# A change to a kernel

A Trainium2 kernel in raw Bass. Each change is traced through the code before it is run; then its result is given, and at the end why.

## The inputs

From the reference program:

~~~python
kernel_name = 'mk_gnn_resnorm_d1_gnn_r32_19520d'
_drawn_inputs = setup_inputs
def setup_inputs(seed: int=0):
    np.random.seed(seed)
    _w = jnp.asarray
    def _rec_inputs():
        import jax
        import jax.numpy as jnp
        _gk = jax.random.key(seed)
        x = -0.0008691 + 1 * jax.random.normal(jax.random.fold_in(_gk, 1), (3125, 64), jnp.float32)
        _s = jax.random.randint(jax.random.fold_in(_gk, 2), (25000,), 0, 3125, jnp.int32)
        _d = jax.random.randint(jax.random.fold_in(_gk, 3), (25000,), 0, 3125, jnp.int32)
        _loop = jnp.arange(3125, dtype=jnp.int32)
        src = jnp.concatenate([_s, _d, _loop])
        dst = jnp.concatenate([_d, _s, _loop])
        _o = jnp.argsort(dst, stable=True)
        src = src[_o]
        dst = dst[_o]
        edge_attr_8 = -0.000153872 + 1.00011 * jax.random.normal(jax.random.fold_in(_gk, 12), (53125, 8), jnp.float32)
        return (x, src, dst, edge_attr_8)
    x, src, dst, edge_attr_8 = _rec_inputs()
    def _L0_gnn_setup():
        import jax, jax.numpy as jnp
        import numpy as np
        N_NODES = 625
        N_EDGES = 31250
        C = 64
        H = 64
        N_BASIS = 8
        key = jax.random.key(seed)
        ks = jax.random.split(key, 10)
        def glorot(k, shape):
            fan_in, fan_out = (shape[0], shape[1])
            lim = np.sqrt(6.0 / (fan_in + fan_out)).astype(np.float32)
            return jax.random.uniform(k, shape, jnp.float32, -lim, lim)
        return {'p': jax.random.normal(ks[0], (N_NODES, C), jnp.float32), 'idx_i': jax.random.randint(ks[1], (N_EDGES,), 0, N_NODES), 'idx_j': jax.random.randint(ks[2], (N_EDGES,), 0, N_NODES), 'basis': jax.random.normal(ks[3], (N_EDGES, N_BASIS), jnp.float32), 'pp_W': glorot(ks[4], (C, C)), 'pp_b': jnp.zeros((C,), jnp.float32), 'pi_W1': glorot(ks[5], (2 * C, H)), 'pi_b1': jnp.zeros((H,), jnp.float32), 'pi_W2': glorot(ks[6], (H, H * N_BASIS)), 'ii_W': glorot(ks[7], (H, C)), 'ii_b': jnp.zeros((C,), jnp.float32)}
    _L0_gnn_all = _L0_gnn_setup()
    _L0_gnn_in = {k: v for k, v in _L0_gnn_all.items() if k in ('pp_W', 'pp_b', 'pi_W1', 'pi_b1', 'pi_W2', 'ii_W', 'ii_b')}
    del _L0_gnn_all
    return {'x': x, 'src': src, 'dst': dst, 'edge_attr_8': edge_attr_8, 'L0_gnn_pp_W': _L0_gnn_in['pp_W'], 'L0_gnn_pp_b': _L0_gnn_in['pp_b'], 'L0_gnn_pi_W1': _L0_gnn_in['pi_W1'], 'L0_gnn_pi_b1': _L0_gnn_in['pi_b1'], 'L0_gnn_pi_W2': _L0_gnn_in['pi_W2'], 'L0_gnn_ii_W': _L0_gnn_in['ii_W'], 'L0_gnn_ii_b': _L0_gnn_in['ii_b']}
def setup_inputs(seed=0):
    import zlib
    import numpy as np
    out = dict(_drawn_inputs(seed))
    spreads = {'L0_gnn_pp_b': (0.0, 0.1), 'L0_gnn_pi_b1': (0.0, 0.1), 'L0_gnn_ii_b': (0.0, 0.1)}
    factors = {}
    for name, (base, spread) in spreads.items():
        noise = np.random.default_rng([zlib.crc32(name.encode()), seed]).standard_normal(out[name].shape)
        drawn = base * np.exp(spread * noise) if base else spread * noise
        out[name] = jnp.asarray(drawn.astype(out[name].dtype))
    for name, factor in factors.items():
        out[name] = (out[name] * factor).astype(out[name].dtype)
    return out
~~~

## The kernel

This version passes the check below. Lines that stand in the diff are not repeated here, as marked.

~~~python
import concourse.bass as bass
from concourse import mybir
from contextlib import ExitStack
F32 = mybir.dt.float32
F16 = mybir.dt.float16
BF16 = mybir.dt.bfloat16
I32 = mybir.dt.int32
U32 = mybir.dt.uint32
ALU = mybir.AluOpType
ACT = mybir.ActivationFunctionType
AX = mybir.AxisListType
def gnn_residual_norm_kernel(nc, x, src, dst, basis, pp_w, pp_b, pi_w1, pi_b1, pi_w2, ii_w, ii_b, out):
    P = 128
    N, C = x.shape
    E = src.shape[0]
    NB = basis.shape[1]
    H = ii_w.shape[0]
# ... lines 18 to 24 stand in the diff
    HALF = (N + 1) // 2 + 1
# ... lines 26 to 34 stand in the diff
    with ctx:
        def sb(name, shape, dt=F32):
            return ctx.enter_context(nc.sbuf_tensor(name, shape, dt))
        def sem(name):
            return ctx.enter_context(nc.semaphore(name))
        bank = [ctx.enter_context(nc.psum_tensor(f"bank{i}", [P, 512], F32)) for i in range(8)]
        sums_ps = bank[0:4]
        hv_ps = bank[4:6]
# ... lines 43 to 49 stand in the diff
        ppb_col = sb("ppb_col", [P, 1])
        w2_sb = sb("w2_sb", [H, H * NB])
        iiw_sb = sb("iiw_sb", [H, C])
# ... lines 53 to 61 stand in the diff
        v_parts = sb("v_parts", [P, 2, NB * C], F16)
        zeros = sb("zeros", [P, 512], BF16)
        src_f = sb("src_f", [P, TILES])
        upper = sb("upper", [P, TILES])
        place = sb("place", [P, TILES, 3])
        stage = sb("stage", [P, 2, 2, TG], I32)
        rows = sb("rows", [P, 2, 2, TG, H])
        basis_g = sb("basis_g", [P, 2, TG, NB])
        place_g = sb("place_g", [P, 2, TG, 3])
        h_sb = sb("h_sb", [P, 2, TG, H])
        h_parts = sb("h_parts", [P, 2, TG, 2, H], F16)
        h_turned = sb("h_turned", [P, 2, TG, P], F16)
        prod = sb("prod", [P, 2, TG, NB + 1, C])
        z_sb = sb("z_sb", [P, 2, TG, C])
        msg = sb("msg", [P, 2, TG, C])
# ... lines 77 to 90 stand in the diff
        s_x = sem("s_x")
        s_w = sem("s_w")
        s_w2 = sem("s_w2")
        s_pre = sem("s_pre")
# ... lines 95 to 100 stand in the diff
        s_th = sem("s_th")
        s_ab = sem("s_ab")
        s_abc = sem("s_abc")
        s_w2t = sem("s_w2t")
        s_w2c = sem("s_w2c")
        s_v = sem("s_v")
        s_vc = sem("s_vc")
        s_tables = sem("s_tables")
        staged = sem("staged")
        pool_turns = sem("pool_turns")
        gathered = [sem("gathered0"), sem("gathered1")]
        h_added = sem("h_added")
        h_high = sem("h_high")
        h_ready = sem("h_ready")
        h_transposed = sem("h_transposed")
        h_copied = sem("h_copied")
        hv_ready = sem("hv_ready")
        act_products = sem("act_products")
        dve_products = sem("dve_products")
        z_ready = sem("z_ready")
        activated = sem("activated")
        placed = sem("placed")
        rest_ready = sem("rest_ready")
        parts_ready = sem("parts_ready")
        onehot_ready = sem("onehot_ready")
        scattered = sem("scattered")
        sums_done = sem("sums_done")
# ... lines 128 to 135 stand in the diff
        y_rstd = sem("y_rstd")
        normed = sem("normed")
        stored = sem("stored")
# ... lines 139 to 172 stand in the diff
            pool.wait_ge(s_ident, 1)
            pool.affine_select(out=ident[:, :], in_=ident[:, :], compare_op=ALU.not_equal, fill=1.0,
                               base=0, pattern=[[-1, P]], channel_multiplier=1).then_inc(s_ident, 1)
            pool.iota(node_i[:, :], pattern=[[1, HALF]], base=0, channel_multiplier=0).then_inc(s_iota, 1)
            def gather(g, slot, first):
                pool.wait_ge(staged, g + 1)
                if not first:
                    pool.wait_ge(h_added, g - 1)
                pool.sem_inc(pool_turns, 1)
                for t in range(TG):
                    for i, table in enumerate((a_table, b_table)):
                        pool.indirect_dma_start(
                            rows[:, slot, i, t, :], None, table[:, :],
                            bass.IndirectOffsetOnAxis(stage[:, slot, i, t:t + 1].bitcast(U32), 0)
                        ).then_inc(gathered[slot], 16)
            pool.wait_ge(s_tables, N_TABLES)
            gather(0, 0, True)
            gather(1, 1, True)
            with pool.Fori(1, GROUPS // 2) as i:
                gather(2 * i, 0, False)
                gather(2 * i + 1, 1, False)
        @block.vector
        def _(dve):
            v = nc.vector
            step = [0]
            def chain(inst):
# ... lines 199 to 205 stand in the diff
            v.memset(index[:, :, EPP:TILES], 0)
            v.memset(basis_sb[:, EPP, :], 0.0).then_inc(s_pre, 1)
# ... lines 208 to 214 stand in the diff
                v.tensor_copy(stage[:, slot, :, :], index[:, :, bass.ds(TG * g, TG)]).then_inc(staged, 1)
            dve.wait_ge(s_index, 16 * 4)
            stage_index(0, 0)
            stage_index(1, 1)
            for b in range(4):
                dve.wait_ge(s_xt, b + 1)
                n = min(512, BLK * P - 512 * b)
                v.tensor_copy(x_turned[:, 512 * b:512 * b + n], bank[b][:, 0:n]).then_inc(s_xc, 1)
            dve.wait_ge(s_w, 16 * 11)
# ... lines 224 to 232 stand in the diff
                          bank[4][0:H, :].rearrange("j (b k) -> j b k", k=H).unsqueeze(2).to_broadcast([H, NB, 2, H])
                          ).then_inc(s_w2c, 1)
            dve.wait_ge(s_v, 1)
            chain(v.tensor_copy(v_f[:, :], bank[5][:, :]))
            chain(v.tensor_copy(v_parts[:, 0, :], v_f[:, :]))
            v.tensor_tensor(v_parts[:, 1, :], v_f[:, :], v_parts[:, 0, :], ALU.subtract).then_inc(s_vc, 1)
            dve.wait_ge(s_iota, 1)
            v.tensor_copy(node_row[:, :], node_i[:, :])
            chain(v.tensor_copy(src_f[:, :], index[:, 0, :]))
            chain(v.tensor_scalar(upper[:, :], src_f[:, :], float(HALF), None, ALU.is_ge))
            for rows_of, cols in ((slice(0, P), slice(0, EPP)), (slice(0, TAIL), slice(EPP, TILES))):
                v.scalar_tensor_tensor(out=place[rows_of, cols, 0], in0=upper[rows_of, cols], scalar=-float(HALF),
                                       in1=src_f[rows_of, cols], op0=ALU.mult, op1=ALU.add)
# ... lines 246 to 251 stand in the diff
                dve.wait_ge(gathered[slot], 2 * TG * 16 * (pair + 1))
                if stage_next:
                    stage_index(g + 2, slot)
                v.tensor_tensor(h_sb[:, slot, :, :], rows[:, slot, 0, :, :], rows[:, slot, 1, :, :],
                                ALU.add).then_inc(h_added, 1)
                v.tensor_copy(basis_g[:, slot, :, :], basis_sb[:, bass.ds(TG * g, TG), :])
                dve.wait_ge(h_added, g + 1)
                v.tensor_copy(h_parts[:, slot, :, 0, :], h_sb[:, slot, :, :]).then_inc(h_high, 1)
                dve.wait_ge(h_high, g + 1)
# ... lines 261 to 273 stand in the diff
                v.tensor_copy(place_g[:, slot, :, :], place[:, bass.ds(TG * g, TG), :]).then_inc(placed, 1)
                dve.wait_ge(placed, g + 1)
                if not first:
                    dve.wait_ge(scattered, TG * (g - 1))
                for t in range(TG):
                    v.tensor_scalar(onehot[:, slot, t, :], node_row[:, :], place_g[:, slot, t, 0:1], None,
                                    ALU.is_equal).then_inc(onehot_ready, 1)
                dve.wait_ge(activated, g + 1)
# ... lines 282 to 338 stand in the diff
            a = nc.scalar
            act.wait_ge(s_pre, 1)
            for h in range(2):
                part = slice(64 * h, 64 * h + 64)
                act.dma_start(w_diag[part, h, :], pp_w[:, :]).then_inc(s_w, 16)
                for tab in range(2):
                    act.dma_start(w1_diag[part, tab, h, :], pi_w1[tab * C:(tab + 1) * C, :]).then_inc(s_w, 16)
                act.dma_start(ppb_col[part, :], pp_b.rearrange("(p o) -> p o", o=1)).then_inc(s_w, 16)
                act.dma_start(b1_row[:, 0, h, :], pi_b1.rearrange("(o c) -> o c", o=1).to_broadcast([P, H])).then_inc(s_w, 16)
            act.dma_start(iiw_sb[:, :], ii_w[:, :]).then_inc(s_w, 16)
            act.dma_start(w2_sb[:, :], pi_w2[:, :]).then_inc(s_w2, 16)
            act.wait_ge(s_w, 16 * 11)
            for b in range(4):
                act.wait_ge(s_p1, b + 1)
# ... lines 353 to 406 stand in the diff
            for b in range(4):
                pe.wait_ge(s_xc, b + 1)
                n = min(512, BLK * P - 512 * b)
                m.matmul(bank[4 + b][:, 0:n], w_diag[:, :, :].rearrange("p h c -> p (h c)"),
                         x_turned[:, 512 * b:512 * b + n], start=True, stop=True).then_inc(s_p1, 1)
            for j in range(BLK):
                pe.wait_ge(s_th, j // 4 + 1)
                last = m.matmul(bank[j // 2][:, (j % 2) * 256:(j % 2 + 1) * 256], p1_turned[:, j * P:(j + 1) * P],
                                w1_diag[:, :, :, :].rearrange("p a h c -> p (a h c)"), start=True, stop=True)
                if j % 2 == 1 or j == BLK - 1:
                    last.then_inc(s_ab, 1)
            pe.wait_ge(s_w2, 16)
            pe.wait_ge(s_abc, (BLK + 1) // 2)
            w2_b = w2_sb[:, :].rearrange("k (j b) -> k b j", b=NB)
            for b in range(NB):
                last = m.transpose(bank[4][0:H, b * H:(b + 1) * H], w2_b[:, b, :], ident[0:H, 0:H])
            last.then_inc(s_w2t, 1)
            pe.wait_ge(s_w2c, 1)
            for b in range(NB):
                last = m.matmul(bank[5][:, b * C:(b + 1) * C], w2_turned[:, b, :, :].rearrange("j d k -> j (d k)"),
                                iiw_sb[:, :], start=True, stop=True)
            last.then_inc(s_v, 1)
            for b in range(4):
                m.matmul(sums_ps[b][:, 0:SB_COLS], zeros[:, 0:P], zeros[:, 0:SB_COLS], start=True, stop=False,
                         skip_group_check=True)
            pe.wait_ge(s_vc, 1)
            def transpose_h(g, slot):
                pe.wait_ge(h_ready, g + 1)
                for t in range(TG):
                    last = m.transpose(turn_ps[slot][:, t * P // 2:(t + 1) * P // 2].bitcast(F16),
                                       h_parts[:, slot, t, :, :].rearrange("p a k -> p (a k)"), ident16[:, :])
                last.then_inc(h_transposed, 1)
# ... lines 439 to 445 stand in the diff
                elif not first:
                    pe.wait_ge(dve_products, g)
                for part in range(2):
# ... lines 449 to 490 stand in the diff
        'L0_gnn_pi_W2', 'L0_gnn_ii_W', 'L0_gnn_ii_b']
def kernel(**inputs):
    import numpy as _np
    import concourse.bacc as _bacc
    from concourse import mybir as _mybir
    from concourse.bass_utils import run_bass_kernel_spmd as _run
    nc = _bacc.Bacc("TRN2", target_bir_lowering=False, num_devices=1)
    arrays, args = {}, []
    for name in _INS:
        a = _np.ascontiguousarray(inputs[name])
        arrays[f"in_{name}_dram"] = a
        args.append(nc.dram_tensor(f"in_{name}_dram", a.shape, _mybir.dt.from_np(a.dtype), kind="ExternalInput").ap())
    shape = inputs['x'].shape
    args.append(nc.dram_tensor("out_0_dram", tuple(shape), _mybir.dt.float32, kind="ExternalOutput").ap())
    gnn_residual_norm_kernel(nc, *args)
    r = _run(nc, [arrays], core_ids=[0])
    return r.results[0]["out_0_dram"]
~~~

## The check

Each version is built for the chip and then run in the instruction-level simulator with its race detector on. The run must end, and the outputs must be finite and agree with the reference within bounds. A version can fail by a data race, a semaphore race, a deadlock, NaN or inf, wrong values, a read of memory that it has not written, or a refusal by the build. The simulator fills memory that was never written with NaN and refuses most reads of bytes that still belong to an earlier tile.

## Change 1, to the kernel above

~~~diff
--- before.py
+++ after.py
@@ -18,7 +18,7 @@
     EPP = E // P
     TAIL = E - P * EPP
     TG = 4
-    TA = 3
+    TA = 4
     TILES = EPP + 1
     GROUPS = TILES // TG
     assert TILES % (2 * TG) == 0 and TAIL <= P and C == H == 64
@@ -26,9 +26,12 @@
     REST = N - HALF
     SB_COLS = HALF // 4
     assert HALF % 4 == 0 and SB_COLS <= 512
-    FULL = HALF // P
-    BLK = FULL + 1
-    HTAIL = (HALF - FULL * P, REST - FULL * P)
+    BLK = -(-HALF // P)
+    FULL = HALF // BLK
+    HTAIL = (HALF - FULL * BLK, REST - FULL * BLK)
+    USED = FULL + 1
+    assert all(0 < n < BLK for n in HTAIL) and 96 <= FULL < P
+    CHUNKS = [(lo, min(lo + 4, BLK)) for lo in range(0, BLK, 4)]
     a_table = nc.dram_tensor("a_table", (N, H), F32, kind="Internal").ap()
     b_table = nc.dram_tensor("b_table", (N, H), F32, kind="Internal").ap()
     ctx = ExitStack()
@@ -43,7 +46,7 @@
         turn_ps = bank[6:8]
         index = sb("index", [P, 2, TILES], I32)
         basis_sb = sb("basis_sb", [P, TILES, NB])
-        x_sb = sb("x_sb", [P, BLK, 2, C])
+        x_sb = sb("x_sb", [P, 2, BLK, C])
         w_diag = sb("w_diag", [P, 2, C])
         w1_diag = sb("w1_diag", [P, 2, 2, H])
         b1_row = sb("b1_row", [P, 2, 2, H])
@@ -53,9 +56,10 @@
         ident = sb("ident", [P, P])
         node_i = sb("node_i", [P, HALF], I32)
         node_row = sb("node_row", [P, HALF], F16)
+        x_pairs = sb("x_pairs", [P, BLK, 2, C])
         x_turned = sb("x_turned", [P, BLK * P])
         p1_turned = sb("p1_turned", [P, BLK * P])
-        ab_sb = sb("ab_sb", [P, BLK, 2, 2, H])
+        ab_sb = sb("ab_sb", [P, 2, 2, BLK, H])
         ident16 = sb("ident16", [P, P], F16)
         w2_turned = sb("w2_turned", [H, NB, 2, H])
         v_f = sb("v_f", [P, NB * C])
@@ -77,14 +81,18 @@
         split = sb("split", [P, 2, TG, 2, C], F16)
         parts = sb("parts", [P, 2, TG, 2, 2, C], F16)
         onehot = sb("onehot", [P, 2, TG, HALF], F16)
-        agg = sb("agg", [P, HALF])
-        y = sb("y", [P, BLK, 2, C])
-        sq = sb("sq", [P, BLK, 2, C])
-        mean = sb("mean", [P, BLK, 2])
-        var = sb("var", [P, BLK, 2])
-        std = sb("std", [P, BLK, 2])
-        rstd = sb("rstd", [P, BLK, 2])
+        agg = sb("agg", [P, USED * BLK])
+        y = sb("y", [P, 2, BLK, C])
+        sq = sb("sq", [P, 2, BLK, C])
+        x_sum = sb("x_sum", [P, 2, BLK])
+        xc = sb("xc", [P, 2, BLK, C])
+        centre = sb("centre", [P, P])
+        mean_of = sb("mean_of", [P, P])
+        var = sb("var", [P, 2, BLK])
+        std = sb("std", [P, 2, BLK])
+        rstd = sb("rstd", [P, 2, BLK])
         eps = sb("eps", [P, 1])
+        root_eps = sb("root_eps", [P, 1])
         s_index = sem("s_index")
         s_basis = sem("s_basis")
         s_iib = sem("s_iib")
@@ -95,6 +103,7 @@
         s_ident = sem("s_ident")
         s_iota = sem("s_iota")
         s_dve = sem("s_dve")
+        s_pairs = sem("s_pairs")
         s_xt = sem("s_xt")
         s_xc = sem("s_xc")
         s_p1 = sem("s_p1")
@@ -128,8 +137,7 @@
         agg_ready = sem("agg_ready")
         agg_turned = sem("agg_turned")
         y_ready = sem("y_ready")
-        y_mean = sem("y_mean")
-        centred = sem("centred")
+        s_centre = sem("s_centre")
         squared = sem("squared")
         y_var = sem("y_var")
         y_std = sem("y_std")
@@ -139,34 +147,36 @@
         block = ctx.enter_context(nc.Block())
         def halves(t):
             for h in range(2):
-                lo = h * HALF
-                yield h, t[lo:lo + FULL * P, :].rearrange("(j p) c -> p j c", p=P), \
-                    t[lo + FULL * P:lo + FULL * P + HTAIL[h], :]
-        N_TABLES = 8 * 16
+                lo, mid = h * HALF, h * HALF + FULL * BLK
+                yield h, t[lo:mid, :].rearrange("(p j) c -> p j c", j=BLK), \
+                    t[mid:mid + HTAIL[h], :].rearrange("(o j) c -> o j c", o=1)
+        def write_table(eng, table, i):
+            for lo, hi in ((0, 4), (4, 8), (8, BLK)):
+                eng.wait_ge(s_abc, (hi + 1) // 2)
+                for h, whole, last in halves(table):
+                    eng.dma_start(whole[:, lo:hi, :], ab_sb[0:FULL, i, h, lo:hi, :]).then_inc(s_tables, 16)
+                    if lo == 0:
+                        eng.dma_start(last, ab_sb[FULL:USED, i, h, 0:HTAIL[h], :]).then_inc(s_tables, 16)
+        N_TABLES = 16 * 16
         @block.sync
         def _(sp):
             sp.wait_ge(s_pre, 1)
             for h, whole, last in halves(x):
-                sp.dma_start(x_sb[:, 0:FULL, h, :], whole).then_inc(s_x, 16)
-                sp.dma_start(x_sb[0:HTAIL[h], FULL, h, :], last).then_inc(s_x, 16)
+                sp.dma_start(x_sb[0:FULL, h, :, :], whole).then_inc(s_x, 16)
+                sp.dma_start(x_sb[FULL:USED, h, 0:HTAIL[h], :], last).then_inc(s_x, 16)
             for i, v in enumerate((src, dst)):
                 sp.dma_start(index[:, i, 0:EPP], v[0:P * EPP].rearrange("(p t) -> p t", t=EPP)).then_inc(s_index, 16)
                 sp.dma_start(index[0:TAIL, i, EPP:TILES], v[P * EPP:E].rearrange("(p t) -> p t", t=1)).then_inc(s_index, 16)
-            sp.wait_ge(s_abc, (BLK + 1) // 2)
-            for h, whole, last in halves(a_table):
-                sp.dma_start(whole, ab_sb[:, 0:FULL, 0, h, :]).then_inc(s_tables, 16)
-                sp.dma_start(last, ab_sb[0:HTAIL[h], FULL, 0, h, :]).then_inc(s_tables, 16)
+            write_table(sp, a_table, 0)
             sp.dma_start(basis_sb[:, 0:EPP, :], basis[0:P * EPP, :].rearrange("(p t) b -> p t b", t=EPP)).then_inc(s_basis, 16)
             sp.dma_start(basis_sb[0:TAIL, EPP, :], basis[P * EPP:E, :]).then_inc(s_basis, 16)
-            for q in range(4):
-                lo, hi = 4 * q, min(4 * q + 4, BLK)
+            for q, (lo, hi) in enumerate(CHUNKS):
                 sp.wait_ge(normed, q + 1)
                 for h, whole, last in halves(out):
-                    if hi <= FULL:
-                        sp.dma_start(whole[:, lo:hi, :], y[:, lo:hi, h, :]).then_inc(stored, 16)
-                    else:
-                        sp.dma_start(last, y[0:HTAIL[h], FULL, h, :]).then_inc(stored, 16)
-            sp.wait_ge(stored, 16 * 8)
+                    sp.dma_start(whole[:, lo:hi, :], y[0:FULL, h, lo:hi, :]).then_inc(stored, 16)
+                    if lo == 0:
+                        sp.dma_start(last, y[FULL:USED, h, 0:HTAIL[h], :]).then_inc(stored, 16)
+            sp.wait_ge(stored, 16 * (2 * len(CHUNKS) + 2))
         @block.gpsimd
         def _(pool):
             pool.memset(ident[:, :], 0.0).then_inc(s_ident, 1)
@@ -199,7 +209,7 @@
                 step[0] += 1
                 inst.then_inc(s_dve, 1)
                 dve.wait_ge(s_dve, step[0])
-            v.memset(x_sb[:, FULL, :, :], 0.0)
+            v.memset(x_sb[96:P, :, :, :], 0.0)
             v.memset(w_diag[:, :, :], 0.0)
             v.memset(w1_diag[:, :, :, :], 0.0)
             v.memset(b1_row[:, :, :, :], 0.0)
@@ -208,7 +218,10 @@
             v.memset(place[:, EPP:TILES, :], 0.0)
             v.memset(zeros[:, :], 0.0)
             v.memset(eps[:, :], 1e-5)
-            v.memset(y[:, FULL, :, :], 0.0)
+            v.memset(agg[:, HALF:USED * BLK], 0.0)
+            dve.wait_ge(s_x, 16 * 4)
+            for lo, hi in CHUNKS:
+                v.tensor_copy(x_pairs[:, lo:hi, :, :].rearrange("p j h c -> p h j c"), x_sb[:, :, lo:hi, :]).then_inc(s_pairs, 1)
             dve.wait_ge(s_ident, 2)
             v.tensor_copy(ident16[:, :], ident[:, :])
             def stage_index(g, slot):
@@ -224,9 +237,9 @@
             for q in range((BLK + 1) // 2):
                 dve.wait_ge(s_ab, q + 1)
                 k = min(2, BLK - 2 * q)
-                v.tensor_tensor(ab_sb[:, 2 * q:2 * q + k, :, :, :].rearrange("p j a h c -> p j (a h c)"),
-                                bank[q][:, 0:k * 256].rearrange("p (j n) -> p j n", n=256),
-                                b1_row[:, :, :, :].rearrange("p a h c -> p (a h c)").unsqueeze(1).to_broadcast([P, k, 256]),
+                v.tensor_tensor(ab_sb[:, :, :, 2 * q:2 * q + k, :].rearrange("p a h j c -> p (a h) j c"),
+                                bank[q][:, 0:k * 256].rearrange("p (j n c) -> p n j c", n=4, c=H),
+                                b1_row[:, :, :, :].rearrange("p a h c -> p (a h) c").unsqueeze(2).to_broadcast([P, 4, k, H]),
                                 ALU.add).then_inc(s_abc, 1)
             dve.wait_ge(s_w2t, 1)
             v.tensor_copy(w2_turned[:, :, :, :],
@@ -246,6 +259,17 @@
                 v.tensor_scalar(place[rows_of, cols, 1], upper[rows_of, cols], -1.0, 1.0, ALU.mult, ALU.add)
                 last = v.tensor_copy(place[rows_of, cols, 2], upper[rows_of, cols])
             chain(last)
+            chain(v.memset(mean_of[:, :], 0.0))
+            for h in range(2):
+                last = v.memset(mean_of[64 * h:64 * h + 64, C * h:C * h + C], 1.0 / C)
+            chain(last)
+            v.tensor_tensor(centre[:, :], ident[:, :], mean_of[:, :], ALU.subtract).then_inc(s_centre, 1)
+            chain(v.tensor_reduce(x_sum[:, :, :], x_sb[:, :, :, :], axis=AX.X, op=ALU.add))
+            chain(v.scalar_tensor_tensor(out=xc[:, :, :, :].rearrange("p h j c -> p (h j) c"),
+                                         in0=x_sum[:, :, :].rearrange("p h j -> p (h j)").unsqueeze(2).to_broadcast([P, 2 * BLK, C]),
+                                         scalar=-1.0 / C, in1=x_sb[:, :, :, :].rearrange("p h j c -> p (h j) c"),
+                                         op0=ALU.mult, op1=ALU.add))
+            chain(v.tensor_scalar(xc[:, :, :, :], xc[:, :, :, :], 2.0, None, ALU.mult))
             dve.wait_ge(s_basis, 16 * 2)
             dve.wait_ge(s_iib, 16 * 2 * TG)
             def take_h(g, pair, slot, stage_next):
@@ -261,13 +285,15 @@
                 v.tensor_tensor(h_parts[:, slot, :, 1, :], h_sb[:, slot, :, :], h_parts[:, slot, :, 0, :],
                                 ALU.subtract).then_inc(h_ready, 1)
             def sum_products(g, slot):
-                dve.wait_ge(hv_ready, TG * (g + 1))
+                if TA < TG:
+                    dve.wait_ge(hv_ready, TG * (g + 1))
                 for t in range(TA, TG):
                     v.tensor_tensor(prod[:, slot, t, 0:NB, :], hv_ps[t % 2][:, :].rearrange("p (b c) -> p b c", c=C),
                                     basis_g[:, slot, t, :].unsqueeze(2).to_broadcast([P, NB, C]),
                                     ALU.mult).then_inc(dve_products, 1)
                 dve.wait_ge(act_products, TA * (g + 1))
-                dve.wait_ge(dve_products, g + 1)
+                if TA < TG:
+                    dve.wait_ge(dve_products, g + 1)
                 v.tensor_reduce(z_sb[:, slot, :, :], prod[:, slot, :, :, :].rearrange("p t b c -> p t c b"),
                                 axis=AX.X, op=ALU.add).then_inc(z_ready, 1)
             def scatter_operands(g, slot, first):
@@ -282,57 +308,45 @@
                 v.tensor_tensor(split[:, slot, :, 1, :], msg[:, slot, :, :], split[:, slot, :, 0, :],
                                 ALU.subtract).then_inc(rest_ready, 1)
                 dve.wait_ge(rest_ready, g + 1)
-                for t in range(TG):
-                    for half in range(2):
-                        last = v.tensor_scalar(parts[:, slot, t, :, half, :], split[:, slot, t, :, :],
-                                               place_g[:, slot, t, 1 + half:2 + half], None, ALU.mult)
+                for part in range(2):
+                    last = v.tensor_tensor(parts[:, slot, :, part, :, :],
+                                           split[:, slot, :, part, :].unsqueeze(2).to_broadcast([P, TG, 2, C]),
+                                           place_g[:, slot, :, 1:3].unsqueeze(3).to_broadcast([P, TG, 2, C]),
+                                           ALU.mult)
                 last.then_inc(parts_ready, 1)
             take_h(0, 0, 0, True)
-            take_h(1, 0, 1, True)
-            sum_products(0, 0)
-            for g in (2, 3):
+            for g in (1, 2, 3):
                 take_h(g, g // 2, g % 2, True)
                 sum_products(g - 1, 1 - g % 2)
-                scatter_operands(g - 2, g % 2, True)
+                scatter_operands(g - 1, 1 - g % 2, g < 3)
             with dve.Fori(2, GROUPS // 2 - 1) as i:
                 for slot in range(2):
                     take_h(2 * i + slot, i, slot, True)
                     sum_products(2 * i + slot - 1, 1 - slot)
-                    scatter_operands(2 * i + slot - 2, slot, False)
+                    scatter_operands(2 * i + slot - 1, 1 - slot, False)
             for g in (GROUPS - 2, GROUPS - 1):
                 take_h(g, g // 2, g % 2, False)
                 sum_products(g - 1, 1 - g % 2)
-                scatter_operands(g - 2, g % 2, False)
+                scatter_operands(g - 1, 1 - g % 2, False)
             sum_products(GROUPS - 1, 1)
-            scatter_operands(GROUPS - 2, 0, False)
             scatter_operands(GROUPS - 1, 1, False)
             for b in (0, 2):
-                dve.wait_ge(sums_done, 1)
+                dve.wait_ge(sums_done, b + 1)
                 v.tensor_copy(agg[:, b * SB_COLS:(b + 1) * SB_COLS], sums_ps[b][:, 0:SB_COLS]).then_inc(agg_ready, 1)
-            for q in range(4):
+            for q, (lo, hi) in enumerate(CHUNKS):
                 dve.wait_ge(agg_turned, q + 1)
-                lo, hi = 4 * q, min(4 * q + 4, BLK)
-                k = hi - lo
-                np_ = P if hi <= FULL else HTAIL[0]
-                blocks = (slice(None), slice(lo, hi))
-                v.scalar_tensor_tensor(out=y[0:np_, lo:hi, :, :].rearrange("p j h c -> p (j h c)"),
-                                       in0=x_sb[0:np_, lo:hi, :, :].rearrange("p j h c -> p (j h c)"), scalar=2.0,
-                                       in1=bank[4 + q][0:np_, 0:k * P], op0=ALU.mult, op1=ALU.add).then_inc(y_ready, 1)
-                dve.wait_ge(y_ready, q + 1)
-                v.tensor_reduce(mean[blocks], y[blocks], axis=AX.X, op=ALU.add).then_inc(y_mean, 1)
-                dve.wait_ge(y_mean, 2 * q + 1)
-                v.tensor_scalar(mean[blocks], mean[blocks], 1.0 / C, None, ALU.mult).then_inc(y_mean, 1)
-                dve.wait_ge(y_mean, 2 * q + 2)
-                v.tensor_tensor(y[blocks], y[blocks], mean[blocks].unsqueeze(3).to_broadcast([P, k, 2, C]),
-                                ALU.subtract).then_inc(centred, 1)
-                dve.wait_ge(centred, q + 1)
-                v.tensor_tensor(sq[blocks], y[blocks], y[blocks], ALU.mult).then_inc(squared, 1)
+                v.tensor_tensor(y[0:USED, :, lo:hi, :], xc[0:USED, :, lo:hi, :],
+                                bank[4 + q][0:USED, 0:(hi - lo) * P].rearrange("p (j h c) -> p h j c", h=2, c=C),
+                                ALU.add).then_inc(y_ready, 1)
+            for q, (lo, hi) in enumerate(CHUNKS):
                 dve.wait_ge(squared, q + 1)
-                v.tensor_reduce(var[blocks], sq[blocks], axis=AX.X, op=ALU.add).then_inc(y_var, 1)
+                v.tensor_reduce(var[0:USED, :, lo:hi], sq[0:USED, :, lo:hi, :], axis=AX.X, op=ALU.add).then_inc(y_var, 1)
+            for q, (lo, hi) in enumerate(CHUNKS):
                 dve.wait_ge(y_std, q + 1)
-                v.reciprocal(rstd[blocks], std[blocks]).then_inc(y_rstd, 1)
+                v.reciprocal(rstd[0:USED, :, lo:hi], std[0:USED, :, lo:hi]).then_inc(y_rstd, 1)
                 dve.wait_ge(y_rstd, q + 1)
-                v.tensor_tensor(y[blocks], y[blocks], rstd[blocks].unsqueeze(3).to_broadcast([P, k, 2, C]),
+                v.tensor_tensor(y[0:USED, :, lo:hi, :], y[0:USED, :, lo:hi, :],
+                                rstd[0:USED, :, lo:hi].unsqueeze(3).to_broadcast([USED, 2, hi - lo, C]),
                                 ALU.mult).then_inc(normed, 1)
         @block.scalar
         def _(act):
@@ -353,54 +367,60 @@
                 n = min(512, BLK * P - 512 * b)
                 a.activation(p1_turned[:, 512 * b:512 * b + n], bank[4 + b][:, 0:n], ACT.Tanh,
                              bias=ppb_col[:, 0:1]).then_inc(s_th, 1)
-            act.wait_ge(s_abc, (BLK + 1) // 2)
-            for h, whole, last in halves(b_table):
-                act.dma_start(whole, ab_sb[:, 0:FULL, 1, h, :]).then_inc(s_tables, 16)
-                act.dma_start(last, ab_sb[0:HTAIL[h], FULL, 1, h, :]).then_inc(s_tables, 16)
+            write_table(act, b_table, 1)
             for slot in range(2):
                 for t in range(TG):
                     act.dma_start(prod[:, slot, t, NB, :],
                                   ii_b.rearrange("(o c) -> o c", o=1).to_broadcast([P, C])).then_inc(s_iib, 16)
-            def products(g, slot):
+            def copy_h(g, slot):
                 act.wait_ge(h_transposed, g + 1)
                 a.activation(h_turned[:, slot, :, :], turn_ps[slot][:, 0:TG * P // 2].bitcast(F16).rearrange("p (t e) -> p t e", e=P),
                              ACT.Copy).then_inc(h_copied, 1)
-                for t in range(TA):
-                    act.wait_ge(hv_ready, TG * g + t + 1)
-                    for b in range(NB):
-                        last = a.activation(prod[:, slot, t, b, :], hv_ps[t % 2][:, b * C:(b + 1) * C], ACT.Copy,
-                                            scale=basis_g[:, slot, t, b:b + 1])
-                    last.then_inc(act_products, 1)
+            def products(g, slot, t):
+                act.wait_ge(hv_ready, TG * g + t + 1)
+                for b in range(NB):
+                    last = a.activation(prod[:, slot, t, b, :], hv_ps[t % 2][:, b * C:(b + 1) * C], ACT.Copy,
+                                        scale=basis_g[:, slot, t, b:b + 1])
+                last.then_inc(act_products, 1)
             def messages(g, slot, first):
                 act.wait_ge(z_ready, g + 1)
                 if not first:
                     act.wait_ge(parts_ready, g - 1)
                 a.activation(msg[:, slot, :, :], z_sb[:, slot, :, :], ACT.Tanh)
                 a.activation(split[:, slot, :, 0, :], z_sb[:, slot, :, :], ACT.Tanh).then_inc(activated, 1)
-            products(0, 0)
+            def group(g, slot, first_messages, back=True):
+                copy_h(g, slot)
+                for t in range(TA):
+                    products(g, slot, t)
+                    if t == 0 and back:
+                        messages(g - 1, 1 - slot, first_messages)
+            group(0, 0, True, back=False)
             for g in (1, 2, 3):
-                products(g, g % 2)
-                messages(g - 1, 1 - g % 2, g < 3)
+                group(g, g % 2, g < 3)
             with act.Fori(2, GROUPS // 2) as i:
                 for slot in range(2):
-                    products(2 * i + slot, slot)
-                    messages(2 * i + slot - 1, 1 - slot, False)
+                    group(2 * i + slot, slot, False)
             messages(GROUPS - 1, 1, False)
+            a.activation(root_eps[:, :], eps[:, :], ACT.Sqrt)
             for b in (1, 3):
-                act.wait_ge(sums_done, 1)
+                act.wait_ge(sums_done, b + 1)
                 a.activation(agg[:, b * SB_COLS:(b + 1) * SB_COLS], sums_ps[b][:, 0:SB_COLS], ACT.Copy).then_inc(agg_ready, 1)
-            for q in range(4):
-                lo, hi = 4 * q, min(4 * q + 4, BLK)
+            for q, (lo, hi) in enumerate(CHUNKS):
+                act.wait_ge(y_ready, q + 1)
+                a.activation(sq[0:USED, :, lo:hi, :], y[0:USED, :, lo:hi, :], ACT.Square).then_inc(squared, 1)
+            for q, (lo, hi) in enumerate(CHUNKS):
                 act.wait_ge(y_var, q + 1)
-                a.activation(std[:, lo:hi, :], var[:, lo:hi, :], ACT.Sqrt, bias=eps[:, 0:1], scale=1.0 / C).then_inc(y_std, 1)
+                a.activation(std[0:USED, :, lo:hi], var[0:USED, :, lo:hi], ACT.Sqrt, bias=eps[0:USED, 0:1],
+                             scale=1.0 / C).then_inc(y_std, 1)
         @block.tensor
         def _(pe):
             m = nc.tensor
-            pe.wait_ge(s_x, 16 * 4)
             pe.wait_ge(s_ident, 2)
             for j in range(BLK):
+                if j % 4 == 0:
+                    pe.wait_ge(s_pairs, j // 4 + 1)
                 last = m.transpose(bank[j // 4][:, (j % 4) * P:(j % 4 + 1) * P],
-                                   x_sb[:, j, :, :].rearrange("p h c -> p (h c)"), ident[:, :])
+                                   x_pairs[:, j, :, :].rearrange("p h c -> p (h c)"), ident[:, :])
                 if j % 4 == 3 or j == BLK - 1:
                     last.then_inc(s_xt, 1)
             pe.wait_ge(s_w, 16 * 11)
@@ -439,7 +459,10 @@
             def times_v(g, slot, t, first):
                 if t == 0:
                     pe.wait_ge(h_copied, g + 1)
-                if t >= 2:
+                if TA == TG:
+                    if not (first and t < 2):
+                        pe.wait_ge(act_products, TG * g + t - 1)
+                elif t >= 2:
                     pe.wait_ge(act_products, TA * g + t - 1)
                 elif not first and t == 0:
                     pe.wait_ge(act_products, TA * g)
@@ -449,42 +472,42 @@
                     last = m.matmul(hv_ps[t % 2][:, :], h_turned[:, slot, t, :], v_parts[:, part, :],
                                     start=(part == 0), stop=(part == 1))
                 last.then_inc(hv_ready, 1)
-            def scatter_tile(g, slot, t):
+            def scatter_tile(g, slot, t, close=False):
                 if t == 0:
                     pe.wait_ge(parts_ready, g + 1)
                 pe.wait_ge(onehot_ready, TG * g + t + 1)
-                for part in range(2):
-                    for b in range(4):
-                        last = m.matmul(sums_ps[b][:, 0:SB_COLS],
-                                        parts[:, slot, t, part, :, :].rearrange("p h c -> p (h c)"),
-                                        onehot[:, slot, t, b * SB_COLS:(b + 1) * SB_COLS],
-                                        start=False, stop=False, skip_group_check=True)
-                last.then_inc(scattered, 1)
+                for part, b in [(p, b) for b in range(4) for p in range(2)] if close else [(p, b) for p in range(2) for b in range(4)]:
+                    last = m.matmul(sums_ps[b][:, 0:SB_COLS],
+                                    parts[:, slot, t, part, :, :].rearrange("p h c -> p (h c)"),
+                                    onehot[:, slot, t, b * SB_COLS:(b + 1) * SB_COLS],
+                                    start=False, stop=close and part == 1, skip_group_check=True)
+                    if close and part == 1:
+                        last.then_inc(sums_done, 1)
+                if not close:
+                    last.then_inc(scattered, 1)
             def group(g, slot, first=False, back=True):
                 transpose_h(g, slot)
                 for t in range(TG):
-                    if back and t != 2:
-                        scatter_tile(g - 3, 1 - slot, {0: 0, 1: 1, 3: 2}[t])
+                    if back and t != 1:
+                        scatter_tile(g - 2, slot, max(t - 1, 0))
                     times_v(g, slot, t, first)
                 if back:
-                    scatter_tile(g - 3, 1 - slot, TG - 1)
+                    scatter_tile(g - 2, slot, TG - 1)
             for g in range(4):
-                group(g, g % 2, first=g == 0, back=g == 3)
+                group(g, g % 2, first=g == 0, back=g >= 2)
             with pe.Fori(2, GROUPS // 2) as i:
                 for slot in range(2):
                     group(2 * i + slot, slot)
-            for g in range(GROUPS - 3, GROUPS):
+            for g in range(GROUPS - 2, GROUPS):
                 for t in range(TG):
-                    scatter_tile(g, g % 2, t)
-            for b in range(4):
-                last = m.matmul(sums_ps[b][:, 0:SB_COLS], zeros[:, 0:P], zeros[:, 0:SB_COLS], start=False, stop=True,
-                                skip_group_check=True)
-            last.then_inc(sums_done, 1)
+                    scatter_tile(g, g % 2, t, close=(g, t) == (GROUPS - 1, TG - 1))
             pe.wait_ge(agg_ready, 4)
             pe.wait_ge(z_ready, GROUPS)
+            pe.wait_ge(s_centre, 1)
+            agg_by_block = agg[:, :].rearrange("p (n j) -> p j n", j=BLK)
             for j in range(BLK):
-                n = P if j < FULL else HTAIL[0]
-                last = m.transpose(bank[4 + j // 4][0:n, (j % 4) * P:(j % 4 + 1) * P], agg[:, j * P:j * P + n], ident[:, :])
+                last = m.matmul(bank[4 + j // 4][0:USED, (j % 4) * P:(j % 4 + 1) * P], agg_by_block[:, j, :],
+                                centre[:, :], start=True, stop=True)
                 if j % 4 == 3 or j == BLK - 1:
                     last.then_inc(agg_turned, 1)
 _INS = ['x', 'src', 'dst', 'edge_attr_8', 'L0_gnn_pp_W', 'L0_gnn_pp_b', 'L0_gnn_pi_W1', 'L0_gnn_pi_b1',
~~~

### Trace

1. The hunks in order.
 - Constants: `TA` 3→4; BLK/FULL/HTAIL/USED/CHUNKS redefined.
 - Buffers: `x_sb`, `ab_sb`, `y`, `sq`, `var`, `std`, `rstd` get new layouts; `x_pairs`, `xc`, `x_sum`, `centre`, `mean_of`, `root_eps` are new; `agg` grows.
 - Semaphores: `s_pairs`, `s_centre` in; `y_mean`, `centred` out.
 - Sync: x load, table writes in chunks, output store.
 - Vector: memsets, pair copies, new `ab_sb` addition, `centre`/`xc`, `parts` by broadcast, scatter one group earlier, new tail.
 - Scalar: messages inside the group, all products, Square and Sqrt tail.
 - Tensor: `s_pairs` waits, `times_v` waits, `scatter_tile` with `close`, centring matmul.

2. Sizes. N=3125 and E=53125 give EPP=415, TAIL=5, TILES=416, GROUPS=104. HALF=1564, REST=1561, SB_COLS=391. BLK=13, FULL=120, HTAIL=(4,1), USED=121. The assert holds: 4 and 1 lie in (0,13), and 96≤120<128. CHUNKS is (0,4),(4,8),(8,12),(12,13).

3. Node mapping. Half h, partition p, block j hold node h*1564+13p+j; the remaining nodes sit in partition 120, j 0..3 (h=0) and j 0 (h=1). Does a read meet unwritten bytes of `x_sb`? `v.memset(x_sb[96:P, :, :, :], 0.0)` precedes the `s_pre` increment, and the loads follow `sp.wait_ge(s_pre, 1)`. Partitions 0..119 are fully loaded. The reads follow `dve.wait_ge(s_x, 16 * 4)`, the full count of four DMAs. Closed.

4. `x_pairs`. Four copies write all 13 blocks, each incrementing `s_pairs`. The tensor queue waits 1..4 at j=0,4,8,12, and block j belongs to chunk j//4. The vector wait on `s_x` comes after `s_pre`, so the loads cannot be waiting on it. No cycle.

5. `ab_sb`. The matmul's 256 columns are (a h c). The bank view `"p (j n c) -> p n j c"` with n=4 matches `"p a h j c -> p (a h) j c"`: a's stride is twice h's, so they merge. The bias is [P,4,k,64]. For q=6, k=1. Three free dimensions and one PSUM input; the Trainium skill's PSUM page permits at most one PSUM tensor input to VectorE.

6. Table writes. Chunk ends 4, 8, 13 wait for `s_abc` 2, 4, 7, which cover blocks 0..3, 0..7, 0..12. The tail at lo=0 reads at most j 0..3, covered by 2. Later additions touch other j. DMAs per table: 3*2+2=8; 16 in all, matching `N_TABLES = 16 * 16`. The gathers wait for the full total.

7. Product turns. Can `hv_ps[t % 2]` be overwritten early? Tile 4g+t reuses the bank of 4g+t-2, needing `act_products` ≥4g+t-1, the exact wait `TG * g + t - 1`. Group 1, t=0 waits 3; group 103, t=3 waits 414. Only group 0, t=0,1 skip it: banks 4 and 5 were then released by `s_w2c` and `s_vc`. With TA=4, no printed wait still asks for `dve_products`, since its `elif` is not reached and `TA < TG` guards the vector side.

8. `prod` reuse. The scalar queue writes group g's tile 0 before `messages(g - 1)`. The reader of that slot was reduction g-2; `messages(g-2)` in scalar group g-1 waited `z_ready` ≥ g-1. Ordered. `basis_g` for g is rewritten after the vector queue waited for `act_products` 4(g-1) in `sum_products(g-2)`, so its readers are done.

9. Could the earlier scatter form a cycle? Trip g=1: the vector queue does take_h(1), sum 0, scatter 0, which waits `activated` 1. That needs scalar copy_h(1), products(1,0), then messages(0) with `z_ready` 1. products(1,0) needs `hv_ready` 5, from tensor group 1, which has no back scatter and needs `h_ready` 2 and `act_products` 3. All are available.
 Trip g: scatter g-1 needs `activated` g, hence tensor group g up to t=0. That first runs `scatter_tile(g - 2, slot, 0)`, needing `parts_ready` g-1 from vector trip g-1, already done. Closed.

10. Operand slots. Scatter g waits `scattered` ≥4(g-1), meaning groups 0..g-2 were consumed. Group 2 is the first non-first call (`g < 3` false at g=3) and waits 4, which tensor group 2 delivers at its end. The last, g=103, waits 408: groups 0..101, the last scattered in tensor group 103. The tile order `max(t - 1, 0)` for t=0,2,3 gives 0,1,2, then 3. Complete. `msg` and `split` are rewritten for g only after `parts_ready` ≥ g-1; groups 0 and 1 are first. `z_sb` is rewritten after the `activated` wait of two groups before.

11. `parts`. Output [P,4,2,64], in0 `split` broadcast over half, in1 `place_g[..., 1:3]` broadcast over C. Element (t,half,c) equals split(t,part,c)*place(t,1+half), as the old loop computed. Part 0 is released by `activated`, part 1 by the `rest_ready` wait, `place_g` by `placed`.

12. Closing. Trips 102 and 103 are scattered after the loop. For the last tile the order is bank-major, with `stop` and `sums_done` at part 1 of each bank. The Trainium skill's TensorE page says matmuls complete in program order, so count b+1 means banks 0..b are finished. Vector waits 1 and 3, scalar 2 and 4. No reader shares a bank with a live writer. The final tile gives no `scattered`, but the greatest wait is 408.

13. Centring. Does `agg` columns 1564..1572 hold data? `v.memset(agg[:, HALF:USED * BLK], 0.0)` fills them; 121*13=1573. `agg_ready` 4 needs all four copies. `agg_by_block[:, j, :]` picks column 13n+j, matching `y`'s layout. `centre` is identity minus 1/64 on each diagonal 64-block; the transposed-stationary product yields the centred aggregate. `mean_of` is zeroed, chained, then filled, chained. `xc` is 2(x-mean), so `y` equals the old centred 2x+agg.
 Banks 4..7: `z_ready` 104 implies every product was read, and the `turn_ps` copies precede those products.

14. Tail. Vector writes `y` per bank after `agg_turned`; scalar squares after `y_ready`; reduction after `squared`; Sqrt after `y_var`; reciprocal after `y_std`; multiply after its own `y_rstd` wait. Scalar's read of `y` precedes the in-place multiply through this chain. Unused places in partition 120 have variance 0 plus eps, finite. Stores: four chunks of two plus two tails, 10, equal to `2 * len(CHUNKS) + 2`. The tail store at q=0 reads j 0..3, already normalised. `root_eps` is written and never read; `eps` was set long before.

15. Space. `x_pairs`, `xc` (6656 bytes each), two 512-byte matrices and small items add about 14 KiB. The declared buffers sum to near 177 KiB against the roughly 208 KiB usable in the Trainium skill's SBUF page.

16. Nothing followed to a failure. The riskiest new access is the per-bank read of `sums_ps` while the last tile still writes other banks; bank-major order with `sums_done` b+1 closes it. The remaining risk is the builder's treatment of the new access patterns. The forecast is a pass.

Verdict before the run: it passes the check (chance of passing: 87 in 100).

### Result

The version passed the check.

## Why change 1 passed

A near version failed with a data race:

~~~text
RaceCondition: Single-core race (core 0)
WRITE(mean_of) without proper synchronization with prior op WRITE(mean_of) which is DVE instruction #42, but this WRITE is only synchronized with DVE instructions through #41.
Prior Instruction I-285 : DVE Memset wait:S[s_dve]>=5 out=[dt.float32@mean_of_set:[[128, 128], [1, 128]]] mode=Const constant=0 
Current Instruction I-286 : DVE Memset out=[dt.float32@mean_of_set:[[128, 64], [1, 64]]] mode=Const constant=1015021568 
~~~

From that version to this one:

~~~diff
--- before.py
+++ after.py
@@ -260,5 +260,5 @@
                 last = v.tensor_copy(place[rows_of, cols, 2], upper[rows_of, cols])
             chain(last)
-            v.memset(mean_of[:, :], 0.0)
+            chain(v.memset(mean_of[:, :], 0.0))
             for h in range(2):
                 last = v.memset(mean_of[64 * h:64 * h + 64, C * h:C * h + C], 1.0 / C)
~~~

The place most easily broken is the build-up of `mean_of`. `chain(v.memset(mean_of[:, :], 0.0))` zeroes the whole 128×128 tile, and two fills then write 1/64 over its diagonal 64-blocks. `chain` adds `inst.then_inc(s_dve, 1)` and then `dve.wait_ge(s_dve, step[0])`, so each fill starts after the zeroing has completed.

The near version differs only in issuing that memset without `chain`. Its message names the pair: I-285, constant 0 over 128 columns on 128 partitions, and I-286, constant 1015021568 (the bits of 1/64) over a 64×64 block. I-286 was synchronised with Vector instructions only through #41, while the zeroing was #42. The rule that decides this comes from the message: program order on the Vector queue does not count as ordering two overlapping writes. The Trainium skill's VectorE page warns of the same for a read after a write, but states nothing for two writes; the effect on the chip is not run.

The two fills need no wait between them, since they share neither partitions nor columns. `chain(last)` then waits on the second, and the subtraction into `centre` follows. Elsewhere `sums_done` counts banks in order and `act_products` frees each `hv_ps` bank.

The trace in hindsight. The forecast was right. Step 13 holds the line that the near version lacks: "`mean_of` is zeroed, chained, then filled, chained". Step 16 ranked the per-bank `sums_ps` read as riskiest, and the near run shows the other place. Recounts agree: 1573 `agg` columns, waits 3 and 414 in step 7, 408 in step 10, 10 stores in step 14, and 181192 declared bytes, about 177 KiB, in step 15. The pass settles step 16's doubt about how the builder takes the new access patterns, in build and simulator only. No step rested on left-out lines.

To carry over. When a change builds a constant tile by clearing all of it and then overwriting parts on the same Vector queue, check that a semaphore wait that covers the clear, or an explicit drain, stands between the clear and the first overlapping write; raw Bass code gets none from program order.
